# A change to a kernel

A Trainium2 kernel in Tile for eight cores. Each change is traced through the code before it is run; then its result is given, and at the end why.

## The inputs

From the reference program:

~~~python
kernel_name = 'mk_prb_d1_jaxref_r4_7a048c'
~~~

The reference program's inputs, by name, type and shape, before any split over the cores:

~~~text
L0_attn_x: bfloat16 [16, 512, 256]
L0_attn_w_down_q: bfloat16 [128, 256]
L0_attn_w_down_kv: bfloat16 [128, 256]
L0_attn_w_up_q: bfloat16 [1024, 128]
L0_attn_w_up_k: bfloat16 [1024, 128]
L0_attn_w_up_v: bfloat16 [1024, 128]
L0_attn_w_out: bfloat16 [256, 1024]
L0_attn_ln_scale: bfloat16 [256]
L0_attn_ln_bias: bfloat16 [256]
L0_ffn_centroids: bfloat16 [8, 256]
L0_ffn_ln_g: bfloat16 [256]
L0_ffn_ln_b: bfloat16 [256]
L0_ffn_w1: bfloat16 [8, 256, 1024]
L0_ffn_b1: bfloat16 [8, 1024]
L0_ffn_w2: bfloat16 [8, 1024, 256]
L0_ffn_b2: bfloat16 [8, 256]
~~~

## The kernel

This version passes the check below.

~~~python
from contextlib import nullcontext
import numpy as np
from statistics import NormalDist
import concourse.bass as bass
import concourse.tile as tile
from concourse import mybir
from concourse.kernels.custom_comms.mesh import tile_mesh_allgather_device
AF = mybir.ActivationFunctionType
ALU = mybir.AluOpType
AX = mybir.AxisListType
F32 = mybir.dt.float32
F16 = mybir.dt.float16
BF = mybir.dt.bfloat16
I32 = mybir.dt.int32
EPS = 1e-5
GROUPS = [list(range(8))]
SHARD = ("core_a", "core_b", "hbm")
T, E, C = 8192, 8, 1024
OFF = 14
STEPS = 2
FFN_AT = 9
OP0_AT = 14
def input_shard_spec():
    return {
        "L0_attn_x": (SHARD, None, None),
        "L0_ffn_w1": (SHARD, None, None),
        "L0_ffn_b1": (SHARD, None),
        "L0_ffn_w2": (SHARD, None, None),
        "L0_ffn_b2": (SHARD, None),
    }
def _consts():
    f = 1.0 / 10000.0 ** (np.arange(0, 64, 2, dtype=np.float32) / 64)
    f = np.concatenate([f, f])[::2]
    col = np.arange(512)
    ang = np.outer(f, ((col % 128) * 4 + col // 128).astype(np.float32))
    cos = np.concatenate([np.cos(ang)] * 4, 0).astype(np.float16)
    s = np.sin(ang)
    sin = np.concatenate([-s, s, -s, s], 0).astype(np.float16)
    nd = NormalDist()
    cf = np.zeros((128, 64), np.float32)
    for e in range(7):
        q = 1 / (8 - e)
        z = nd.inv_cdf(1 - q)
        cf[:, e] = z
        cf[:, 8 + e] = 1 / ((T - C * e) * nd.pdf(z))
        cf[:, 16 + e] = OFF * cf[:, 8 + e]
    for e in range(8):
        cf[:, 24 + e] = C * e - 1
    p = np.arange(128)
    for i in range(8):
        cf[:, 32 + i] = p * 8 + i
    cf[:, 40] = 8 * p
    iota = np.zeros((8, 128), np.float16)
    for i in range(8):
        iota[i] = p * 8 + i
    iota = np.broadcast_to(iota.reshape(1, 1024), (128, 1024)).astype(np.float16)
    tri = np.triu(np.ones((128, 128), np.float32), 1)
    ident = np.eye(128, dtype=np.float32)
    ones = np.ones((128, 128), np.float32)
    f32c = np.concatenate([cf, ident, tri, ones], 1)
    sel = np.zeros((128, 2, 128), np.float16)
    for j in range(2):
        sel[j, j] = 1
        sel[64 + j, j] = 1
    f16c = np.concatenate([cos, sin, iota, ident.astype(np.float16), sel.reshape(128, 256)], 1).astype(np.float16)
    return f32c, f16c
def kernel(tc: tile.TileContext, ins: dict, outs: list) -> None:
    nc = tc.nc
    V, S, PE, G = nc.vector, nc.scalar, nc.tensor, nc.gpsimd
    out = outs[0]
    f32c, f16c = _consts()
    d_f32 = nc.inline_tensor(f32c, name="cf32")
    d_f16 = nc.inline_tensor(f16c, name="cf16")
    fall = nc.dram_tensor("fall", [T, 256], BF)
    pid = nc.partition_id()
    hall = nc.dram_tensor("hall", [T, 256], F16)
    with tc.sbuf_pool(name="k", bufs=1) as kp, tc.sbuf_pool(name="w", bufs=2) as wp, \
            tc.sbuf_pool(name="st", bufs=3) as st, tc.psum_pool(name="ps", bufs=1) as pp:
        def ex_tile():
            return pp.tile([128, 2, 512], F32, name="ex", tag="ex", bufs=3)
        def mx_tile(dt=F32, n=512):
            if dt == F32:
                return pp.tile([128, 512], F32, name="mx", tag="av", bufs=1)[:, 0:n]
            return pp.tile([128, 2, 1024], dt, name="mx", tag="ex", bufs=3)[:, 0, 0:n]
        def rt_tile(n, dt=F32):
            return pp.tile([128, n], dt, name="rt", tag="rt", bufs=1)
        xt = kp.tile([128, 8, 256], BF, name="xt")
        xin = ins["L0_attn_x"].rearrange("b (p q) d -> b p q d", q=4)
        nc.sync.dma_start(out=xt[:, 0:4, :], in_=xin[0])
        nc.scalar.dma_start(out=xt[:, 4:8, :], in_=xin[1])
        rows = kp.tile([32, 128], BF, name="rows")
        def row_load(r0_, r1_, nm, pat):
            nc.sync.dma_start(out=rows[r0_:r1_, :], in_=ins["L0_" + nm].rearrange(pat, p=128))
        cf = kp.tile([128, 448], F32, name="cf")
        nc.sync.dma_start(out=cf[:], in_=d_f32[:, :])
        ch = kp.tile([128, 2048 + 128 + 256], F16, name="ch")
        row_load(0, 2, "attn_ln_scale", "(c p) -> c p")
        row_load(2, 4, "attn_ln_bias", "(c p) -> c p")
        row_load(4, 6, "ffn_ln_g", "(c p) -> c p")
        row_load(6, 8, "ffn_ln_b", "(c p) -> c p")
        row_load(8, 16, "ffn_b1", "o (c p) -> (o c) p")
        row_load(16, 32, "ffn_centroids", "e (c p) -> (e c) p")
        nc.scalar.dma_start(out=ch[:], in_=d_f16[:, :])
        wnat = kp.tile([128, 2, 256], BF, name="wnat")
        nc.sync.dma_start(out=wnat[:, 0, :], in_=ins["L0_attn_w_down_q"][:, :])
        nc.sync.dma_start(out=wnat[:, 1, :], in_=ins["L0_attn_w_down_kv"][:, :])
        early = kp.tile([128, 8192], BF, name="early", tag="big")
        unat = early[:, 0:3072].rearrange("p (k a j) -> p k a j", k=3, a=8)
        onat = early[:, 3072:5120].rearrange("p (a j) -> p a j", a=2)
        xT = early[:, 5120:7168].rearrange("p (c t) -> p c t", c=2)
        for k, n in enumerate(("q", "k", "v")):
            nc.sync.dma_start(out=unat[:, k], in_=ins["L0_attn_w_up_" + n].rearrange("(a p) j -> p a j", p=128))
        nc.sync.dma_start(out=onat, in_=ins["L0_attn_w_out"].rearrange("(a p) j -> p a j", p=128))
        w1 = kp.tile([128, 2, 1024], BF, name="w1")
        w2 = kp.tile([128, 8, 256], BF, name="w2")
        b2 = kp.tile([128, 256], BF, name="b2")
        def ffn_loads():
            nc.sync.dma_start(out=w1[:], in_=ins["L0_ffn_w1"].rearrange("o (c p) f -> p (o c) f", p=128))
            nc.sync.dma_start(out=w2[:], in_=ins["L0_ffn_w2"].rearrange("o (c p) f -> p (o c) f", p=128))
            nc.sync.dma_start(out=b2[:], in_=ins["L0_ffn_b2"][:, :].to_broadcast([128, 256]))
        zc, invc, tgc, ebc, iotar, pcol = (cf[:, 0:7], cf[:, 8:15], cf[:, 16:23], cf[:, 24:32], cf[:, 32:40], cf[:, 40:41])
        ident32, tri, ones32 = cf[:, 64:192], cf[:, 192:320], cf[:, 320:448]
        cosT, sinT, iota16 = ch[:, 0:512], ch[:, 512:1024], ch[:, 1024:2048]
        ident16 = ch[:, 2048:2176]
        sel16 = ch[:, 2176:2432].rearrange("p (j m) -> p j m", j=2)
        identb = kp.tile([128, 128], BF, name="identb")
        V.tensor_copy(out=identb[:], in_=ident32)
        onesb = kp.tile([128, 128], BF, name="onesb")
        V.memset(onesb[:], 1.0)
        avgb = kp.tile([128, 128], BF, name="avgb")
        G.memset(avgb[:], 1.0 / 128.0)
        warm = kp.tile([128, 1], F32, name="warm")
        V.memset(warm[:], 1.0)
        S.activation(out=warm[:], in_=warm[:], func=AF.Sqrt)
        mv = kp.tile([128, 8, 2], F32, name="mv")
        rr = kp.tile([128, 2, 8], F32, name="rr")
        hat = kp.tile([128, 8, 256], F16, name="hat", tag="hat")
        hT = kp.tile([128, 2, 1024], F16, name="hT")
        pc = kp.tile([128, 32], F32, name="pc")
        mcol = mv[:, :, 0:1].rearrange("p i o -> p (i o)")
        r0 = rr[:, 0, :]
        r1 = rr[:, 1, :]
        def norm_tokens(b):
            ts = slice(4 * b, 4 * b + 4)
            for i in range(4 * b, 4 * b + 4):
                bs = st.tile([128, 6], F32, name="bs")
                V.bn_stats(out=bs[:], in_=xt[:, i, :])
                V.bn_aggr(out=mv[:, i, :], in_=bs[:])
            vcol = mv[:, ts, 1:2].rearrange("p i o -> p (i o)")
            V.tensor_scalar(out=rr[:, 0, ts], in0=vcol, scalar1=1.0 + EPS, scalar2=EPS * EPS, op0=ALU.mult, op1=ALU.add)
            V.tensor_scalar(out=rr[:, 1, ts], in0=vcol, scalar1=EPS, scalar2=None, op0=ALU.add)
            S.activation(out=rr[:, :, ts], in_=rr[:, :, ts], func=AF.Sqrt)
            V.reciprocal(rr[:, :, ts], rr[:, :, ts])
            for i in range(4 * b, 4 * b + 4):
                V.tensor_scalar(out=hat[:, i, :], in0=xt[:, i, :], scalar1=mv[:, i, 0:1], scalar2=r0[:, i:i + 1], op0=ALU.subtract, op1=ALU.mult)
        def norm_transposes(b):
            tp = pp.tile([128, 2, 1024], F16, name="mx", tag="ex", bufs=3)
            for c in range(2):
                for i in range(4):
                    PE.transpose(tp[:, c, i * 128:(i + 1) * 128], hat[:, 4 * b + i, c * 128:(c + 1) * 128], ident16)
                dst = hT[:, c, b * 512:(b + 1) * 512]
                if c == 0:
                    S.activation(out=dst, in_=tp[:, c, 0:512], func=AF.Identity, scale=pc[:, c:c + 1], bias=pc[:, 2 + c:3 + c])
                else:
                    V.tensor_scalar(out=dst, in0=tp[:, c, 0:512], scalar1=pc[:, c:c + 1], scalar2=pc[:, 2 + c:3 + c], op0=ALU.mult, op1=ALU.add)
        norm_tokens(0)
        pc_ps = rt_tile(32, BF)
        PE.transpose(pc_ps[:], rows[:], identb[0:32, 0:32])
        V.tensor_copy(out=pc[:], in_=pc_ps[:])
        wdT = kp.tile([128, 2, 2, 128], BF, name="wdT")
        tp = mx_tile(BF, 512)
        for k in range(2):
            for c in range(2):
                PE.transpose(tp[:, (2 * k + c) * 128:(2 * k + c + 1) * 128], wnat[:, k, c * 128:(c + 1) * 128], identb[:])
        S.copy(out=wdT[:].rearrange("p a b c -> p (a b c)"), in_=tp[:])
        norm_transposes(0)
        wuT = kp.tile([128, 3, 1024], BF, name="wuT")
        def wu_unit(k):
            tp = mx_tile(BF, 1024)
            for a in range(8):
                PE.transpose(tp[:, a * 128:(a + 1) * 128], unat[:, k, a, :], identb[:])
            if k == 2:
                S.copy(out=wuT[:, k, :], in_=tp[:])
                return
            for eo in range(2):
                dst = wuT[:, k, :].rearrange("p (h o f) -> p o h f", o=2, f=32)[:, eo]
                src = tp[:].rearrange("p (h f o) -> p o h f", o=2, f=32)[:, eo]
                if k == 0:
                    S.activation(out=dst, in_=src, func=AF.Copy, scale=0.125)
                else:
                    V.tensor_copy(out=dst, in_=src)
        wu_unit(0)
        wu_unit(1)
        every = kp.tile([128, 8, 80], F32, name="every")
        def scores():
            gc = kp.tile([128, 2, 8], F32, name="gc")
            for c in range(2):
                V.tensor_scalar(out=gc[:, c, :], in0=pc[:, 16:32].rearrange("p (e c) -> p c e", c=2)[:, c, :],
                                scalar1=pc[:, 4 + c:5 + c], scalar2=None, op0=ALU.mult)
            gb = kp.tile([128, 2, 16], BF, name="gb")
            V.tensor_copy(out=gb[:, :, 0:8], in_=gc[:])
            V.tensor_tensor(out=gb[:, :, 8:16], in0=gc[:], in1=gb[:, :, 0:8], op=ALU.subtract)
            for c in range(2):
                tp = mx_tile(BF, 1024)
                for i in range(8):
                    PE.transpose(tp[:, i * 128:(i + 1) * 128], xt[:, i, c * 128:(c + 1) * 128], identb[:])
                S.copy(out=xT[:, c, :], in_=tp[:])
            sc = rt_tile(144)
            for i in range(8):
                for c in range(2):
                    PE.matmul(sc[:, i * 16:(i + 1) * 16], lhsT=xT[:, c, i * 128:(i + 1) * 128], rhs=gb[:, c, :], start=(c == 0), stop=(c == 1))
            for c in range(2):
                PE.matmul(sc[:, 128:144], lhsT=onesb[:], rhs=gb[:, c, :], start=(c == 0), stop=(c == 1))
            scs = kp.tile([128, 9, 2, 8], F32, name="scs")
            V.tensor_copy(out=scs[:].rearrange("p i h e -> p (i h e)"), in_=sc[:])
            sx = kp.tile([128, 9, 8], F32, name="sx")
            V.tensor_tensor(out=sx[:], in0=scs[:, :, 0, :], in1=scs[:, :, 1, :], op=ALU.add)
            own80 = kp.tile([128, 80], F32, name="own")
            own = own80[:, 0:64].rearrange("p (e i) -> p e i", e=8)
            tmp = kp.tile([128, 8, 8], F32, name="tmp")
            V.tensor_tensor(out=tmp[:], in0=mcol.unsqueeze(1).to_broadcast([128, 8, 8]), in1=sx[:, 8, :].unsqueeze(2).to_broadcast([128, 8, 8]), op=ALU.mult)
            V.tensor_tensor(out=tmp[:], in0=sx[:, 0:8, :].rearrange("p i e -> p e i"), in1=tmp[:], op=ALU.subtract)
            V.tensor_tensor(out=own, in0=tmp[:], in1=r0.unsqueeze(1).to_broadcast([128, 8, 8]), op=ALU.mult)
            V.tensor_tensor(out=tmp[:], in0=own, in1=own, op=ALU.mult)
            V.tensor_reduce(out=own80[:, 64:72], in_=own, axis=AX.X, op=ALU.add)
            V.tensor_reduce(out=own80[:, 72:80], in_=tmp[:], axis=AX.X, op=ALU.add)
            lp = rt_tile(16)
            PE.matmul(lp[:], lhsT=ones32, rhs=own80[:, 64:80], start=True, stop=True)
            ms = kp.tile([128, 16], F32, name="ms")
            V.tensor_scalar(out=ms[:], in0=lp[:], scalar1=1.0 / C, scalar2=None, op0=ALU.mult)
            V.tensor_scalar(out=own80[:, 64:72], in0=ms[:, 0:8], scalar1=1.0 / 8, scalar2=None, op0=ALU.mult)
            V.tensor_tensor(out=ms[:, 0:8], in0=ms[:, 0:8], in1=ms[:, 0:8], op=ALU.mult)
            V.tensor_tensor(out=ms[:, 8:16], in0=ms[:, 8:16], in1=ms[:, 0:8], op=ALU.subtract)
            V.tensor_scalar(out=ms[:, 8:16], in0=ms[:, 8:16], scalar1=1.0 / 64, scalar2=0.0, op0=ALU.mult, op1=ALU.max)
            S.activation(out=own80[:, 72:80], in_=ms[:, 8:16], func=AF.Sqrt)
            tile_mesh_allgather_device(tc, every[:], own80[:], "R p f -> S p R f", replica_groups=GROUPS)
        woT = kp.tile([128, 8, 256], BF, name="woT")
        base = kp.tile([128, 8, 256], F32, name="base")
        def wo_unit(a):
            tp = mx_tile(BF, 1024)
            for h in range(8):
                PE.transpose(tp[:, h * 128:(h + 1) * 128], onat[:, a, h * 128:(h + 1) * 128], identb[:])
            S.copy(out=woT[:, :, a * 128:(a + 1) * 128], in_=tp[:].rearrange("p (h o) -> p h o", h=8))
        def base_unit(i):
            G.tensor_scalar(out=base[:, i, :], in0=xt[:, i, :], scalar1=rc[:, 0, i:i + 1], scalar2=rc[:, 1, i:i + 1], op0=ALU.mult, op1=ALU.add)
        hg = kp.tile([128, 8, 256], F16, name="hg")
        fT = kp.tile([128, 2, 1024], F16, name="fT")
        gl = kp.tile([128, 8, 1024], F16, name="gl", tag="big")
        fo = kp.tile([128, 8, 256], BF, name="fo")
        fg = kp.tile([128, 8, 256], BF, name="fg", tag="hat")
        def ffn_gather():
            for i in range(8):
                G.indirect_dma_start(out=hg[:, i, :], out_offset=None, in_=hall[:, :], in_offset=bass.IndirectOffsetOnAxis(ap=tok[:, i:i + 1], axis=0))
        tok = kp.tile([128, 8], I32, name="tok")
        slot = kp.tile([128, 8], I32, name="slot")
        def routing():
            ev = every[:, :, 0:64].rearrange("p r (e i) -> p e r i", e=8)
            rtr = rt_tile(512)
            sg = kp.tile([128, 16], F32, name="sg")
            V.tensor_reduce(out=sg[:], in_=every[:, :, 64:80].rearrange("p r s -> p s r"), axis=AX.X, op=ALU.add)
            t0 = kp.tile([128, 7], F32, name="t0")
            inv = kp.tile([128, 7], F32, name="inv")
            tg = kp.tile([128, 7], F32, name="tg")
            V.tensor_tensor(out=t0[:], in0=zc, in1=sg[:, 8:15], op=ALU.mult)
            V.tensor_tensor(out=t0[:], in0=t0[:], in1=sg[:, 0:7], op=ALU.add)
            V.tensor_tensor(out=inv[:], in0=invc, in1=sg[:, 8:15], op=ALU.mult)
            V.tensor_tensor(out=tg[:], in0=tgc, in1=sg[:, 8:15], op=ALU.mult)
            O = kp.tile([128, 9, 64], F32, name="O")
            V.memset(O[:, 0, :], 0.0)
            V.memset(O[:, 8, :], 1.0)
            pend = []
            last = [None]
            def after():
                return tc.issue_after(last[0]) if last[0] is not None else nullcontext()
            def chain(op):
                last[0] = op.ins
                return op
            def flush():
                for f in pend:
                    f()
                pend.clear()
            def as_ri(ap):
                return ap.rearrange("p (r i) -> p r i", r=8)
            def masked(o_ap, e):
                m = st.tile([128, 64], F32, name="m", bufs=4)
                V.scalar_tensor_tensor(out=as_ri(m[:]), in0=as_ri(o_ap), scalar=-1e30, in1=ev[:, e], op0=ALU.mult, op1=ALU.add)
                return m
            def count(m, t, target, col):
                junk = st.tile([128, 64], F32, name="junk", bufs=4)
                cnt = st.tile([128, 1], F32, name="cnt", bufs=4)
                last[0] = V.tensor_scalar(out=junk[:], in0=m[:], scalar1=t, scalar2=-target / 128.0, op0=ALU.is_ge, op1=ALU.add, accum_out=cnt[:]).ins
                pend.append(lambda: PE.matmul(rtr[:, col:col + 1], lhsT=ones32, rhs=cnt[:], start=True, stop=True))
                return junk
            class StageA:
                def __init__(self, e, o_ap):
                    self.e, self.k = e, 0
                    self.m = masked(o_ap, e)
                    self.t = t0[:, e:e + 1]
                    self.ask()
                def ask(self):
                    count(self.m, self.t, C - OFF, 400 + self.k)
                def step(self):
                    tn = st.tile([128, 1], F32, name="tn", bufs=8)
                    V.scalar_tensor_tensor(out=tn[:], in0=rtr[:, 400 + self.k:401 + self.k], scalar=inv[:, self.e:self.e + 1], in1=self.t, op0=ALU.mult, op1=ALU.add)
                    self.t = tn[:]
                    self.k += 1
                    if self.k < STEPS:
                        self.ask()
                    else:
                        th = st.tile([128, 1], F32, name="that", bufs=4)
                        V.tensor_tensor(out=th[:], in0=self.t, in1=tg[:, self.e:self.e + 1], op=ALU.subtract)
                        self.that = th
            sel = kp.tile([128, 8, 64], F32, name="sel")
            cum = kp.tile([128, 8, 64], F32, name="cum")
            ne = kp.tile([128, 8], F32, name="ne")
            def scan(e):
                V.tensor_tensor(out=sel[:, e, :], in0=O[:, e + 1, :], in1=O[:, e, :], op=ALU.subtract)
                V.tensor_tensor_scan(out=cum[:, e, :], data0=ones32[:, 0:1].to_broadcast([128, 64]), data1=sel[:, e, :], initial=0.0, op0=ALU.mult, op1=ALU.add)
            def wait():
                yield
                yield
                flush()
                yield
            a = StageA(0, O[:, 0, :])
            yield from wait()
            a.step()
            yield from wait()
            a.step()
            for e in range(7):
                t = a.t
                m = masked(O[:, e, :], e)
                junk = count(m, t, C, 410)
                yield from wait()
                bm = st.tile([128, 64], F32, name="bm")
                V.scalar_tensor_tensor(out=bm[:], in0=junk[:], scalar=-1e30, in1=m[:], op0=ALU.mult, op1=ALU.add)
                t8 = st.tile([128, 8], F32, name="t8")
                V.max(out=t8[:], in_=bm[:])
                for j in range(3):
                    pend.append(lambda j=j: PE.matmul(rtr[:, j * 128:(j + 1) * 128], lhsT=t8[:, j:j + 1].to_broadcast([128, 128]), rhs=ident32, start=True, stop=True))
                kk = st.tile([128, 1], F32, name="kk")
                V.tensor_scalar(out=kk[:], in0=rtr[:, 410:411], scalar1=2.0, scalar2=385.0, op0=ALU.mult, op1=ALU.add)
                d3 = st.tile([128, 3], F32, name="d3")
                V.tensor_scalar(out=d3[:], in0=t8[:, 0:3], scalar1=t, scalar2=None, op0=ALU.subtract)
                nxt = None
                if e < 6:
                    oa = st.tile([128, 64], F32, name="oa")
                    V.scalar_tensor_tensor(out=oa[:], in0=m[:], scalar=a.that[:], in1=O[:, e, :], op0=ALU.is_ge, op1=ALU.add)
                    nxt = StageA(e + 1, oa[:])
                yield from wait()
                if nxt:
                    nxt.step()
                rk = st.tile([128, 3], F32, name="rk")
                for j in range(3):
                    jk = st.tile([128, 384], F16, name="jk", bufs=1)
                    S.activation(out=jk[:], in_=rtr[:, 0:384], func=AF.Sign, scale=-1.0, bias=t8[:, j:j + 1], accum_out=rk[:, j:j + 1])
                yield
                yield
                yield
                sv = st.tile([128, 1], F32, name="sv")
                eq2 = st.tile([128, 3], F32, name="eq2")
                with after():
                    V.scalar_tensor_tensor(out=eq2[:], in0=rk[:], scalar=kk[:], in1=d3[:], op0=ALU.is_equal, op1=ALU.mult, accum_out=sv[:])
                pend.append(lambda: PE.matmul(rtr[:, 411:412], lhsT=ones32, rhs=sv[:], start=True, stop=True))
                yield from wait()
                thr = st.tile([128, 1], F32, name="thr")
                V.tensor_tensor(out=thr[:], in0=rtr[:, 411:412], in1=t, op=ALU.add)
                V.scalar_tensor_tensor(out=O[:, e + 1, :], in0=m[:], scalar=thr[:], in1=O[:, e, :], op0=ALU.is_ge, op1=ALU.add)
                if nxt:
                    nxt.step()
                    a = nxt
                scan(e)
            scan(7)
            V.tensor_copy(out=ne[:], in_=cum[:, :, 63])
            yield
            yield
            lp = rt_tile(8)
            PE.matmul(lp[:], lhsT=tri, rhs=ne[:], start=True, stop=True)
            yield
            lo = kp.tile([128, 2, 8], F32, name="lo")
            V.tensor_copy(out=lo[:, 0, :], in_=lp[:])
            V.tensor_tensor(out=lo[:, 1, :], in0=lp[:], in1=ne[:], op=ALU.add)
            tab = kp.tile([128, 2, 65], F16, name="tab")
            lod = kp.tile([128, 2], F32, name="lod")
            V.tensor_copy(out=lod[:], in_=lo[:, :, bass.ds(pid, 1)].rearrange("p a o -> p (a o)"))
            V.tensor_scalar(out=tab[:, 0, 0:64], in0=cum[:, bass.ds(pid, 1), :].rearrange("p o c -> p (o c)"), scalar1=lod[:, 0:1], scalar2=None, op0=ALU.add)
            V.tensor_copy(out=tab[:, 0, 64:65], in_=pcol)
            V.tensor_scalar(out=tab[:, 1, :], in0=tab[:, 0, :], scalar1=-1.0, scalar2=None, op0=ALU.mult)
            gq = kp.tile([128, 2, 1024], F16, name="gq")
            for a in range(2):
                V.tensor_scalar(out=gq[:, a, :], in0=iota16, scalar1=lod[:, a:a + 1], scalar2=None, op0=ALU.is_ge)
            tokf = kp.tile([128, 8], F32, name="tokf")
            for h in range(2):
                yield
                yield
                ls = rt_tile(260)
                for j in range(4):
                    i = 4 * h + j
                    for a in range(2):
                        PE.matmul(ls[:, j * 65:(j + 1) * 65], lhsT=gq[:, a, i * 128:(i + 1) * 128], rhs=tab[:, a, :], start=(a == 0), stop=(a == 1))
                yield
                lv = ls[:].rearrange("p (j c) -> p j c", j=4)
                le = st.tile([128, 4, 64], F16, name="le")
                V.tensor_tensor(out=le[:], in0=lv[:, :, 0:64], in1=iotar[:, 4 * h:4 * h + 4].unsqueeze(2).to_broadcast([128, 4, 64]), op=ALU.is_le)
                cr = st.tile([128, 4], F32, name="cr")
                V.tensor_reduce(out=cr[:], in_=le[:], axis=AX.X, op=ALU.add)
                V.scalar_tensor_tensor(out=tokf[:, 4 * h:4 * h + 4], in0=cr[:], scalar=128.0, in1=lv[:, :, 64], op0=ALU.mult, op1=ALU.add)
                c3 = st.tile([128, 4], I32, name="c3")
                V.tensor_copy(out=c3[:], in_=cr[:])
                V.tensor_scalar(out=c3[:], in0=c3[:], scalar1=7, scalar2=None, op0=ALU.bitwise_and)
                V.scalar_tensor_tensor(out=tok[:, 4 * h:4 * h + 4], in0=c3[:], scalar=-127.0, in1=tokf[:, 4 * h:4 * h + 4], op0=ALU.mult, op1=ALU.add)
            ffn_gather()
            yield
            b8 = kp.tile([128, 8], F32, name="b8")
            V.tensor_tensor(out=b8[:], in0=lo[:, 0, :], in1=ebc, op=ALU.add)
            sl = kp.tile([128, 8, 8], F32, name="sl")
            V.tensor_tensor(out=sl[:], in0=cum[:, :, bass.ds(pid * 8, 8)], in1=b8[:].unsqueeze(2).to_broadcast([128, 8, 8]), op=ALU.add)
            V.tensor_tensor(out=sl[:], in0=sl[:], in1=sel[:, :, bass.ds(pid * 8, 8)], op=ALU.mult)
            slf = kp.tile([128, 8], F32, name="slf")
            V.tensor_reduce(out=slf[:], in_=sl[:].rearrange("p e i -> p i e"), axis=AX.X, op=ALU.add)
            V.tensor_copy(out=slot[:], in_=slf[:])
        def ffn_h1():
            for c in range(2):
                tp = mx_tile(F16, 1024)
                for i in range(8):
                    PE.transpose(tp[:, i * 128:(i + 1) * 128], hg[:, i, c * 128:(c + 1) * 128], ident16)
                S.activation(out=fT[:, c, :], in_=tp[:], func=AF.Identity, scale=pc[:, 4 + c:5 + c], bias=pc[:, 6 + c:7 + c])
                yield
            for f in range(8):
                hp = ex_tile()
                for h in range(2):
                    for c in range(2):
                        PE.matmul(hp[:, h, :], lhsT=w1[:, c, f * 128:(f + 1) * 128], rhs=fT[:, c, h * 512:(h + 1) * 512], start=(c == 0), stop=(c == 1))
                S.activation(out=gl[:, f, :], in_=hp[:].rearrange("p a b -> p (a b)"), func=AF.Gelu_apprx_tanh, bias=pc[:, 8 + f:9 + f])
                yield
        def ffn_w2():
            for i in range(8):
                fp = rt_tile(256)
                for f in range(8):
                    PE.matmul(fp[:], lhsT=gl[:, f, i * 128:(i + 1) * 128], rhs=w2[:, f, :], start=(f == 0), stop=False)
                PE.matmul(fp[:], lhsT=avgb[:], rhs=b2[:], start=False, stop=True)
                S.copy(out=fo[:, i, :], in_=fp[:])
                yield
            tile_mesh_allgather_device(tc, fall[:, :].rearrange("(r p i) d -> p r (i d)", r=8, p=128), fo[:].rearrange("p i d -> p (i d)"),
                                       "R p f -> S p R f", replica_groups=GROUPS)
            for i in range(8):
                G.indirect_dma_start(out=fg[:, i, :], out_offset=None, in_=fall[:, :], in_offset=bass.IndirectOffsetOnAxis(ap=slot[:, i:i + 1], axis=0))
            for i in range(8):
                G.tensor_tensor(out=base[:, i, :], in0=base[:, i, :], in1=fg[:, i, :], op=ALU.add)
            yield
        res = kp.tile([128, 8, 256], BF, name="res")
        cosb = cosT.unsqueeze(1).to_broadcast([128, 2, 512])
        sinb = sinT.unsqueeze(1).to_broadcast([128, 2, 512])
        class Batch:
            def __init__(self, b):
                self.b = b
                self.cT = wp.tile([128, 2, 512], F16, name="cT")
                self.Q1 = wp.tile([128, 2, 8, 512], F16, name="Q1")
                self.vv = wp.tile([128, 4, 16, 65], F16, name="vv")
                G.memset(self.vv[:, :, :, 64:65], 1.0)
                self.q2 = {}
            def qkv(self):
                cT, Q1, vv, b = self.cT, self.Q1, self.vv, self.b
                hp = ex_tile()
                for k in range(2):
                    for c in range(2):
                        PE.matmul(hp[:, k, :], lhsT=wdT[:, k, c, :], rhs=hT[:, c, b * 512:(b + 1) * 512], start=(c == 0), stop=(c == 1))
                S.copy(out=cT[:, 0, :], in_=hp[:, 0, :])
                (S.copy if b else V.tensor_copy)(out=cT[:, 1, :], in_=hp[:, 1, :])
                yield
                for g in range(4):
                    for k in range(2):
                        hp = ex_tile()
                        for j in range(2):
                            p = 2 * g + j
                            PE.matmul(hp[:, j, :], lhsT=wuT[:, k, p * 128:(p + 1) * 128], rhs=cT[:, k, :], start=True, stop=True)
                        (V.tensor_copy if k == 1 and b == 0 else S.copy)(out=Q1[:, k, 2 * g:2 * g + 2, :], in_=hp[:])
                        yield
                for kc in range(4):
                    hp = ex_tile()
                    for j in range(2):
                        PE.matmul(hp[:, j, :], lhsT=cT[:, 1, kc * 128:(kc + 1) * 128], rhs=wuT[:, 2, j * 512:(j + 1) * 512], start=True, stop=True)
                    S.copy(out=vv[:, kc, :, 0:64], in_=hp[:].rearrange("p a (h d) -> p (a h) d", d=64))
                    yield
            def swap(self, c, k):
                Q2 = wp.tile([128, 2, 512], F16, name="Q2", bufs=4)
                self.q2[(c, k)] = Q2
                for blk in range(4):
                    o = blk ^ 1
                    self.dma = nc.sync.dma_start(out=Q2[o * 32:(o + 1) * 32], in_=self.Q1[blk * 32:(blk + 1) * 32, k, 2 * c:2 * c + 2, :])
            def rope(self, c, k, e1, e2, e3=None):
                q1 = self.Q1[:, k, 2 * c:2 * c + 2, :]
                q2 = self.q2[(c, k)][:]
                e1.tensor_tensor(out=q1, in0=q1, in1=cosb, op=ALU.mult)
                yield
                e2.tensor_tensor(out=q2, in0=q2, in1=sinb, op=ALU.mult)
                yield
                (e3 or e2).tensor_tensor(out=q1, in0=q1, in1=q2, op=ALU.add)
                yield
        nms = [kp.tile([128, 4, 128], F16, name=f"nm{k}") for k in range(4)]
        for k in range(4):
            G.memset(nms[k][:], 0.0)
        def maxq(n, qc):
            Q1, p = Bs[n // 8].Q1, n % 8
            mp = ex_tile()
            for h in range(2):
                hs = slice(64 * h, 64 * h + 64)
                PE.matmul(mp[:, h, :], lhsT=Q1[hs, 0, p, qc * 128:(qc + 1) * 128], rhs=Q1[hs, 1, p, :], start=True, stop=True)
            o = nms[n % 4][:, qc, :].rearrange("p (h c) -> p h c", h=2)[:, :, 0]
            V.tensor_reduce(out=o, in_=mp[:], axis=AX.X, op=ALU.max, negate=True)
        def maxrow(n):
            nm = nms[n % 4]
            tp = pp.tile([128, 512], F16, name="tpm", tag="av" if n <= FFN_AT else "rt", bufs=1)
            for qc in range(4):
                PE.transpose(tp[:, qc * 128:(qc + 1) * 128], nm[:, qc, :], ident16)
            ng = st.tile([128, 512], F16, name="ng", bufs=2)
            S.copy(out=ng[:], in_=tp[:])
            return ng
        def expk(Q1, P, ng, p, kc):
            hp = ex_tile()
            for h in range(2):
                hs = slice(64 * h, 64 * h + 64)
                PE.matmul(hp[:, h, :], lhsT=Q1[hs, 1, p, kc * 128:(kc + 1) * 128], rhs=Q1[hs, 0, p, :], start=True, stop=False)
            for h in range(2):
                hs = slice(64 * h, 64 * h + 64)
                PE.matmul(hp[:, h, :], lhsT=sel16[hs, 0, :], rhs=ng[hs, :], start=False, stop=True)
            S.activation(out=P[:, kc], in_=hp[:], func=AF.Exp)
        norms = []
        vvset = G.memset(onesb[0:1, 0:1], 1.0)
        class AV:
            def __init__(self, P, vv, p, oT, last):
                self.P, self.vv, self.p, self.oT, self.last = P, vv, p, oT, last
                self.oo = st.tile([128, 4, 2, 64], F16, name="oo")
                self.k = 0
            def step(self):
                h = self.k
                self.k += 1
                av = pp.tile([128, 4, 65], F32, name="av", tag="av", bufs=1)
                for qc in range(4):
                    for kc in range(4):
                        PE.matmul(av[:, qc, :], lhsT=self.P[:, kc, h, qc * 128:(qc + 1) * 128], rhs=self.vv[:, kc, 2 * self.p + h, :], start=(kc == 0), stop=(kc == 3))
                rl = st.tile([128, 4], F32, name="rl", bufs=4)
                if self.last:
                    V.reciprocal(rl[:], av[:, :, 64])
                    V.tensor_tensor(out=self.oo[:, :, h, :], in0=av[:, :, 0:64], in1=rl[:].unsqueeze(2).to_broadcast([128, 4, 64]), op=ALU.mult)
                else:
                    au = st.tile([128, 4, 65], F32, name="au")
                    S.copy(out=au[:], in_=av[:])
                    with tc.high_priority():
                        V.reciprocal(rl[:], au[:, :, 64])
                        norms.append(G.tensor_tensor(out=self.oo[:, :, h, :], in0=au[:, :, 0:64], in1=rl[:].unsqueeze(2).to_broadcast([128, 4, 64]), op=ALU.mult))
            def finish(self, n):
                tp = pp.tile([128, 512], F16, name="tpo", tag="av" if n < FFN_AT else "rt", bufs=1)
                for qc in range(4):
                    PE.transpose(tp[:, qc * 128:(qc + 1) * 128], self.oo[:, qc].rearrange("p h d -> p (h d)"), ident16)
                S.copy(out=self.oT[:, self.p, :], in_=tp[:])
        def outproj(b, oT):
            fin = kp.tile([128, 2, 8, 512], BF, name="fin", tag="big")
            for qc in range(4):
                op = rt_tile(256) if (b == 0 or qc % 2) else mx_tile(F32, 256)
                for a in range(8):
                    PE.matmul(op[:], lhsT=oT[:, a, qc * 128:(qc + 1) * 128], rhs=woT[:, a, :], start=(a == 0), stop=(a == 7))
                yield
                i = 4 * b + qc
                V.tensor_tensor(out=res[:, i, :], in0=op[:], in1=base[:, i, :], op=ALU.add)
                if qc % 2:
                    tile_mesh_allgather_device(tc, fin[:, qc // 2], res[:, i - 1:i + 1, :].rearrange("p i d -> p (i d)"), "R p f -> S p R f", replica_groups=GROUPS)
                    nc.sync.dma_start(out=of[b, :, :, qc - 1:qc + 1, :], in_=fin[:, qc // 2].rearrange("p r (q d) -> p r q d", q=2))
        of = out.rearrange("b s d -> (b s) d").rearrange("(r b p q) d -> b p r q d", r=8, b=2, q=4)
        def run_all(gen):
            for _ in gen:
                pass
        B0, B1 = Batch(0), Batch(1)
        Bs = (B0, B1)
        def b1_units():
            g = B1.qkv()
            next(g)
            yield
            for c in range(4):
                for k in range(2):
                    next(g)
                    B1.swap(c, k)
                    yield
            for _ in g:
                yield
        def b1_rope():
            for c in range(4):
                for k in range(2):
                    yield from B1.rope(c, k, G, G, V)
        q0 = B0.qkv()
        next(q0)
        for c in range(4):
            for k in range(2):
                next(q0)
                B0.swap(c, k)
        norm_tokens(1)
        rc = kp.tile([128, 2, 8], F32, name="rc")
        V.tensor_scalar(out=rc[:, 0, :], in0=r1, scalar1=2.0, scalar2=1.0, op0=ALU.mult, op1=ALU.add)
        V.scalar_tensor_tensor(out=rc[:, 1, :], in0=mcol, scalar=-2.0, in1=r1, op0=ALU.mult, op1=ALU.mult)
        scores()
        for k in range(2):
            run_all(B0.rope(0, k, V, V))
        norm_transposes(1)
        for i in range(8):
            base_unit(i)
        wu_unit(2)
        run_all(q0)
        oTs = [wp.tile([128, 8, 512], F16, name="oT") for _ in range(2)]
        rt = routing()
        bg = b1_units()
        pr = b1_rope()
        h1 = w2g = op0 = None
        todo = [(n, qc) for n in range(16) for qc in range(4)][::-1]
        def adv_max(upto):
            if todo and todo[-1][0] <= upto:
                maxq(*todo.pop())
        with tc.manual_schedule(engines={mybir.EngineType.Activation, mybir.EngineType.PE}):
            for qc in range(4):
                adv_max(15)
            for k in range(2):
                run_all(B0.rope(1, k, G, V))
            ng = maxrow(0)
            prev = prev2 = prev3 = None
            def route():
                if n >= 1 or kc == 3:
                    with tc.high_priority():
                        next(rt, None)
            for n in range(16):
                b, p = n // 8, n % 8
                Q1, vv = Bs[b].Q1, Bs[b].vv
                P = wp.tile([128, 4, 2, 512], F16, name="P")
                if n in (0, 1):
                    for k in range(2):
                        run_all(B0.rope(2 + n, k, G, V))
                if n == 4:
                    with tc.issue_after(B1.dma.ins):
                        ffn_loads()
                if n == 3:
                    tile_mesh_allgather_device(tc, hall[:, :].rearrange("(r p i) d -> p r (i d)", r=8, p=128), hat[:].rearrange("p i d -> p (i d)"),
                                               "R p f -> S p R f", replica_groups=GROUPS)
                for kc in range(4):
                    expk(Q1, P, ng, p, kc)
                    route()
                    adv_max(n + 2 + (n > FFN_AT))
                    if n < 4 and kc == 3:
                        adv_max(n + 2)
                    next(bg, None)
                    route()
                    if n >= 1:
                        for _ in range(1 + kc % 2):
                            with tc.issue_after(norms[-2].ins if len(norms) > 1 else vvset.ins):
                                next(pr, None)
                    if n == 4 and kc < 2:
                        wo_unit(kc)
                    if prev3 and kc == 0:
                        prev3.finish(n)
                    if prev and kc % 2:
                        prev.step()
                    if w2g:
                        next(w2g, None)
                    if kc == (3 if n == 0 else 2) and n < 15:
                        ngn = maxrow(n + 1)
                    if n == FFN_AT and kc > 1:
                        if kc == 2:
                            run_all(rt)
                            hg1 = ffn_h1()
                        next(hg1)
                    if op0:
                        next(op0, None)
                    route()
                prev3, prev2, prev = prev2, prev, AV(P, vv, p, oTs[b], n == 15)
                ng = ngn
                if n == FFN_AT:
                    for _ in hg1:
                        adv_max(n + 5)
                    w2g = ffn_w2()
                if n == OP0_AT:
                    op0 = outproj(0, oTs[0])
            prev3.finish(16)
            prev.step()
            prev2.finish(16)
            prev.step()
            prev.finish(16)
            run_all(op0)
            run_all(outproj(1, oTs[1]))
~~~

## The check

Each version is built for the chip and then run in the instruction-level simulator with its race detector on. The run must end, and the outputs must be finite and agree with the reference within bounds. A version can fail by a data race, a semaphore race, a deadlock, NaN or inf, wrong values, a read of memory that it has not written, or a refusal by the build. The simulator fills memory that was never written with NaN and refuses most reads of bytes that still belong to an earlier tile. Tile gives a tile its slot at its first write; tiles of one tag take their slots in the order in which the code first writes them, while other ready work may be reordered; a deadlock over slots is found when the kernel is built. The race detector takes semaphore waits and drains, with what follows from them, as order. Queue order serves between TensorE's matmuls and transposes, except in the row-tile case below; on another engine it does not order a compute instruction's write after an earlier compute instruction's read, whatever the distance. It also counts as data races, when nothing orders them, two engines on one PSUM bank and 32-partition quadrant, reads included; two matmuls from different row tiles of one tiling mode into one bank and quadrant; and two Pool instructions in which different Q7 cores both read or both write the same 16 partitions, the cores being counted from each operand's start partition. A wait on an engine's compute instruction covers its earlier compute instructions. Most reads of SBUF or PSUM bytes last written under another tensor's name are refused, padding included.

## Change 1, to the kernel above

~~~diff
--- before.py
+++ after.py
@@ -525,6 +525,7 @@
                 PE.matmul(hp[:, h, :], lhsT=sel16[hs, 0, :], rhs=ng[hs, :], start=False, stop=True)
             S.activation(out=P[:, kc], in_=hp[:], func=AF.Exp)
         norms = []
+        late = []
         vvset = G.memset(onesb[0:1, 0:1], 1.0)
         class AV:
             def __init__(self, P, vv, p, oT, last):
@@ -545,9 +546,10 @@
                 else:
                     au = st.tile([128, 4, 65], F32, name="au")
                     S.copy(out=au[:], in_=av[:])
-                    with tc.high_priority():
+                    def norm():
                         V.reciprocal(rl[:], au[:, :, 64])
                         norms.append(G.tensor_tensor(out=self.oo[:, :, h, :], in0=au[:, :, 0:64], in1=rl[:].unsqueeze(2).to_broadcast([128, 4, 64]), op=ALU.mult))
+                    late.append(norm)
             def finish(self, n):
                 tp = pp.tile([128, 512], F16, name="tpo", tag="av" if n < FFN_AT else "rt", bufs=1)
                 for qc in range(4):
@@ -559,12 +561,12 @@
                 op = rt_tile(256) if (b == 0 or qc % 2) else mx_tile(F32, 256)
                 for a in range(8):
                     PE.matmul(op[:], lhsT=oT[:, a, qc * 128:(qc + 1) * 128], rhs=woT[:, a, :], start=(a == 0), stop=(a == 7))
-                yield
                 i = 4 * b + qc
                 V.tensor_tensor(out=res[:, i, :], in0=op[:], in1=base[:, i, :], op=ALU.add)
                 if qc % 2:
                     tile_mesh_allgather_device(tc, fin[:, qc // 2], res[:, i - 1:i + 1, :].rearrange("p i d -> p (i d)"), "R p f -> S p R f", replica_groups=GROUPS)
                     nc.sync.dma_start(out=of[b, :, :, qc - 1:qc + 1, :], in_=fin[:, qc // 2].rearrange("p r (q d) -> p r q d", q=2))
+                yield
         of = out.rearrange("b s d -> (b s) d").rearrange("(r b p q) d -> b p r q d", r=8, b=2, q=4)
         def run_all(gen):
             for _ in gen:
@@ -582,10 +584,16 @@
                     yield
             for _ in g:
                 yield
-        def b1_rope():
-            for c in range(4):
-                for k in range(2):
-                    yield from B1.rope(c, k, G, G, V)
+        def b1_rope(t):
+            i, j = divmod(t - 5, 4)
+            if j == 0 and 0 <= i < 8:
+                mults[i] = B1.rope(i // 2, i % 2, G, G, V)
+                for _ in range(2):
+                    with tc.issue_after(norms[-2].ins if len(norms) > 1 else vvset.ins):
+                        next(mults[i])
+            if j == 1 and 0 <= i - 1 < 8:
+                run_all(mults[i - 1])
+        mults = {}
         q0 = B0.qkv()
         next(q0)
         for c in range(4):
@@ -607,13 +615,12 @@
         oTs = [wp.tile([128, 8, 512], F16, name="oT") for _ in range(2)]
         rt = routing()
         bg = b1_units()
-        pr = b1_rope()
         h1 = w2g = op0 = None
         todo = [(n, qc) for n in range(16) for qc in range(4)][::-1]
         def adv_max(upto):
             if todo and todo[-1][0] <= upto:
                 maxq(*todo.pop())
-        with tc.manual_schedule(engines={mybir.EngineType.Activation, mybir.EngineType.PE}):
+        with tc.manual_schedule(engines={mybir.EngineType.Activation, mybir.EngineType.PE, mybir.EngineType.DVE}):
             for qc in range(4):
                 adv_max(15)
             for k in range(2):
@@ -622,8 +629,7 @@
             prev = prev2 = prev3 = None
             def route():
                 if n >= 1 or kc == 3:
-                    with tc.high_priority():
-                        next(rt, None)
+                    next(rt, None)
             for n in range(16):
                 b, p = n // 8, n % 8
                 Q1, vv = Bs[b].Q1, Bs[b].vv
@@ -640,15 +646,14 @@
                 for kc in range(4):
                     expk(Q1, P, ng, p, kc)
                     route()
+                    while late:
+                        late.pop(0)()
                     adv_max(n + 2 + (n > FFN_AT))
                     if n < 4 and kc == 3:
                         adv_max(n + 2)
                     next(bg, None)
                     route()
-                    if n >= 1:
-                        for _ in range(1 + kc % 2):
-                            with tc.issue_after(norms[-2].ins if len(norms) > 1 else vvset.ins):
-                                next(pr, None)
+                    b1_rope(4 * n + kc)
                     if n == 4 and kc < 2:
                         wo_unit(kc)
                     if prev3 and kc == 0:
@@ -675,6 +680,8 @@
                     w2g = ffn_w2()
                 if n == OP0_AT:
                     op0 = outproj(0, oTs[0])
+            while late:
+                late.pop(0)()
             prev3.finish(16)
             prev.step()
             prev2.finish(16)
~~~

### Trace

1. The hunks in order.
 - `late = []` is added.
 - `AV.step` defers reciprocal and normalise into a closure `norm`. It touches `rl`, `au` and `oo`.
 - `outproj` moves its `yield` after the add and gather. It touches `op` (tags rt, av), `res` and `fin`.
 - `b1_rope` becomes a function of `t`, with `mults`. It touches batch 1's `Q1` and the `Q2` slots.
 - `pr` is removed.
 - `manual_schedule` gains DVE.
 - `route()` loses its priority.
 - `late` is drained after the first `route()` of each trip and once after the loop.

2. Does the closure bind the right values? `h`, `rl`, `au` and `self` are locals of one `step` call, and `norm` is defined in that call, so each closure keeps its own. `late.pop(0)()` empties the list in order, and nothing is appended during the drain.

3. Is `oo` complete before `finish` transposes it? AV(n) steps at trip n+1, kc=1 and kc=3. Its norms are emitted at n+1 kc=2 and n+2 kc=0. `prev3.finish(n)` reaches AV(n) at n+3 kc=0. At the end prev, prev2, prev3 are AV(15), AV(14), AV(13). AV(14)'s second half is pending after n=15 kc=3, and the new `while late` runs before `prev2.finish(16)`. AV(15) is `last` and takes the direct branch. All writes are emitted before the reads, so Tile tracks them.

4. Can the slots of `oo`, `au` and `rl` lock?
 - `oo` (3 slots): AV(n+3) is first written at n+4 kc=2, after `finish` of AV(n) at n+3 kc=0. AV(15)'s tile follows AV(12)'s finish at n=15 kc=0.
 - `au` (3 slots): one is written per odd kc and read one trip later, so at most one or two are live.
 - `rl` (4 slots): first written inside `norm` and read by the next instruction.
 - `av` (1 slot) is still freed by `S.copy(out=au[:], in_=av[:])`, which stays in `step`.

5. `b1_rope(t)`, by hand.
 - t=0 gives (-2,3), t=1 gives (-1,0) and t=2 gives (-1,1); the range tests reject all three.
 - t=5 gives (0,0): `mults[0]` starts, and two `next` calls emit the two Pool multiplies.
 - t=6 gives (0,1): `i - 1` is -1, rejected.
 - t=10 gives (1,1): `run_all(mults[0])` emits the V add.
 - In general rope i multiplies at 5+4i and adds at 10+4i. The last is i=7, at t=33 and t=38, inside the 64 trips.
 - `self.q2[(c, k)]` is filled by swap i at t=1+i, and `next(bg)` precedes the call, so the key exists.

6. Do B1's scores read `Q1` before its late rope? Pair n uses c=(n-8)//2. Its two ropes finish at t=14, 22, 30 and 38 for c=0 to 3.
 - `adv_max`: 4 pops before the loop and 5 per trip for n=0 to 3 make 24, which ends with pair 5. One per kc follows.
 - Pair 8 is at t=24..27 and pair 9 at 28..31 (c=0, done at 14).
 - Pair 10 is at 32..35 and pair 11 at 36..39 (c=1, done at 22).
 - `hg1` has 10 yields and two are used in the loop, so 8 pops after t=39 take pairs 12 and 13 (c=2, done at 30).
 - At n=10 the limit is 13 and nothing pops. Pair 14 starts at t=44 (c=3, done at 38).
 - `expk` for n=8 starts at t=32. Every reader is emitted after its add. The margin for c=3 is six trips, and no reader sees a half-rotated slice.

7. Can the four `Q2` slots lock now that ropes finish later? B1's swap i takes the slot of the tile four places before it.
 - Swaps 0 to 3 wait for B0 ropes c=2 and c=3, emitted at the starts of n=0 and n=1.
 - Swap 4+m waits for B1's rope m, whose add is at t=10+4m. Swap 7 waits for the add at t=22.
 - These are sync-queue DMAs, outside the manual engines. Rope i needs swap i, which needs the add of rope i-4 at t=4i-6, before the multiplies at 5+4i. No circle forms.
 - `ffn_loads` follows `B1.dma`, so it follows t=22; `w1` is first read at n=9 kc=3 (t=39).

8. Does program order on V close a circle with PE and ACT? That needs an instruction waiting on one emitted later.
 - V's first routing reduction waits for the `every` gather, issued in `scores()` before the region; that is only a stall.
 - The rope add waits for Pool multiplies emitted earlier. Those carry an edge from `norms[-2]`, earlier still, or from `vvset` at t=5 when `norms` is empty.
 - `with after()` points from the previous `count`, already emitted.

9. Routing slots under fixed V order.
 - `m` (4): two per expert, so reuse comes two experts later, after m_e's last read in O[e+1].
 - `cnt` (4): at most two await the next `flush`.
 - `tn` (8): two per expert, reused four later.
 - `junk` (4) is read straight after one `wait()`.
 - None needs a later reader to free it.

10. Does the rt bank still hand over in time at n=9? Routing has 6 + 7·12 + 3 + 6 + 1 = 100 yields. Calls: 3 at n=0, 96 over n=1..8, then the 100th is the first `route()` of n=9 kc=0. That emits the last reads of `ls` and stops after `ffn_gather`. `finish(9)`, on tag rt, comes later in that trip. Route counts are unchanged by the diff, and the reads of `ls` precede on V.

11. `outproj` with the moved yield: each `op` is now read by V in the same turn, so no rt or av tile spans a turn. For b=0, turns fall at n=15 kc=0..3, after `finish(15)` in kc=0; `w2g` spent its nine turns by n=12. The add's `base` was updated on Pool in the ninth. `fin` on tag big follows `gl`'s last matmul, and batch 1's `fin` follows batch 0's last store. V may stall for the second gather, but that gather needs only earlier work. The gather helper's body is not printed.

12. Weighing. Arithmetic, operands and engines of each instruction are unchanged; only order and priorities differ. Dropping `high_priority` affects choice among ready work, not the dependencies Tile records. The riskiest new access is the late V add into B1's `Q1`, read by `maxq(14, 0)` at t=44; `run_all(mults[i - 1])` at t=38 closes it. A slot cycle through `Q2` or V's fixed order is the remaining worry, and steps 7 to 9 found none. The forecast is that the version passes.

Verdict before the run: it passes the check (chance of passing: 84 in 100).

### Result

The version passed the check.

## Why change 1 passed

A near version deadlocked:

~~~text
concourse.bass_interp.DeadlockException: Deadlock detected!
Tile tpo_2860 (needed by I-2861, InstMatmult from kernel.py::556) is waiting for a slot of tag 'rt' of pool 'ps' (bufs=1); all of that tag's slots are held by rt_2848.
If the tiles on a line above must be live at the same time, raise bufs= for their tag or give some of them another tag.
Core 0, ins I-2862, InstMatmult from kernel.py::556 deadlocked waiting for instruction I-2861, InstMatmult from kernel.py::556 to start in instruction I-2862
Core 0, ins I-2863, InstMatmult from kernel.py::556 deadlocked waiting for instruction I-2861, InstMatmult from kernel.py::556 to start in instruction I-2863
[cut]
~~~

From that version to this one:

~~~diff
--- before.py
+++ after.py
@@ -562,5 +562,4 @@
                 for a in range(8):
                     PE.matmul(op[:], lhsT=oT[:, a, qc * 128:(qc + 1) * 128], rhs=woT[:, a, :], start=(a == 0), stop=(a == 7))
-                yield
                 i = 4 * b + qc
                 V.tensor_tensor(out=res[:, i, :], in0=op[:], in1=base[:, i, :], op=ALU.add)
@@ -568,4 +567,5 @@
                     tile_mesh_allgather_device(tc, fin[:, qc // 2], res[:, i - 1:i + 1, :].rearrange("p i d -> p (i d)"), "R p f -> S p R f", replica_groups=GROUPS)
                     nc.sync.dma_start(out=of[b, :, :, qc - 1:qc + 1, :], in_=fin[:, qc // 2].rearrange("p r (q d) -> p r q d", q=2))
+                yield
         of = out.rearrange("b s d -> (b s) d").rearrange("(r b p q) d -> b p r q d", r=8, b=2, q=4)
         def run_all(gen):
~~~

The easiest place to break is the end of `outproj(0, …)`. DVE is now in `manual_schedule`, so V keeps written order. `op0` gets four turns at n = 15 (kc = 0..3). The last one writes the qc = 3 group into `rt_tile(256)`, the only slot of tag `rt`.

With the near version's `yield` after the matmuls, V's add, which frees that slot, is written only in `run_all(op0)`. Before it stand `prev3.finish(16)`, whose `tpo` also takes tag `rt`, and `prev.step()`, whose `V.reciprocal(rl[:], av[:, :, 64])` needs PE matmuls behind those transposes. The transposes wait for the slot, the reciprocal for PE, and the add waits behind the reciprocal: a circle. The message shows the first link: `tpo_2860` waits on `rt`, held by `rt_2848`. The code makes that the qc = 3 tile, the last tile of that tag before `finish(16)`; the links through V are read from the code.

Here the `yield` stands after the add and gather, so V's read is written in the same turn and the slot is free before `finish(16)`. In the kernel before change 1 the early `yield` was harmless because DVE was outside `manual_schedule`, so the add could go ahead.

The rule (one slot, fixed order on both engines) comes from the code and the message.

On a chip. No chip run of this version is shown, and a pass in the simulator leaves that open.

The trace in hindsight. Step 11 decided it: "no rt or av tile spans a turn". It did not follow the tail, where `prev3.finish(16)` takes tag `rt`, and step 12 named the `Q1` add as the riskiest access instead.

Step 7 is false in "`w1` is first read at n=9 kc=3 (t=39)": the two in-loop turns of `hg1` (kc = 2 and 3) do the transposes, and the first `w1` matmul comes in `for _ in hg1`, after kc = 3. Step 5 is false in "the range tests reject all three": t = 0 gives j = 3, so the tests on j reject it. Neither affects the outcome.

The pass settles the worries over `Q2` slots and V's fixed order for this build. Step 11 noted that the gather helper is not printed.

To carry over. When an engine is added to a fixed-order schedule, check for each single-slot PSUM tile that the read which frees it is written before the next tile of that tag, including across generator yields and in the code after the loop.
